# A change to a kernel

A Trainium2 kernel in raw Bass. Each change is traced through the code before it is run; then its result is given, and at the end why.

## The inputs

From the reference program:

~~~python
kernel_name = 'mk_gnn_resnorm_d2_gnn_r8_069c86'
~~~

The reference program's inputs, by name, type and shape:

~~~text
x: float32 [1250, 512]
src: int32 [21250]
dst: int32 [21250]
L0_gnn_W: float32 [512, 512]
L0_gnn_a: float32 [1024, 1]
L0_gnn_base_w: float32 [512, 512]
L0_gnn_spline_w: float32 [512, 512, 8]
L1_gnn_W1: float32 [512, 512]
L1_gnn_b1: float32 [512]
L1_gnn_W2: float32 [512, 512]
L1_gnn_b2: float32 [512]
L1_gnn_gamma: float32 [512]
L1_gnn_beta: float32 [512]
~~~

## The kernel

This version passes the check below. Parts that the changes do not touch are left out, as marked.

~~~python
import concourse.bass as bass
from concourse import mybir
from contextlib import ExitStack
F32 = mybir.dt.float32
R32 = mybir.dt.float32r
F16 = mybir.dt.float16
U16 = mybir.dt.uint16
I32 = mybir.dt.int32
ALU = mybir.AluOpType
ACT = mybir.ActivationFunctionType
AX = mybir.AxisListType
N = 1250
F = 512
P = 125
J = N // P
FT = F // 128
E = 21250
KC = E // P
CPB = KC // J
SLACK = 2
NB = 6
CH = 3
W = 418
NP = CH * W
EROWS = 85
EH = KC // EROWS
NS = 8
GRID_STEP = 2.0 / 5
GRID_0 = -3 * GRID_STEP - 1.0
SLOPE = 0.2
ABSENT = 1e30
EPS = 1e-5
HALF = J // 2
HW = HALF * P
STEPS = FT * (NS + 1)
IOTA = N + 2 * P
def at_least(eng, sem, value):
    if isinstance(value, int) and value <= 0:
        return
    eng.wait_ge(sem, value)
class CountingSemaphores:
    def __init__(self, sem, kind):
        self.onehot_ready = sem(kind + "_onehot_ready")
        self.chunks_summed = sem(kind + "_chunks_summed")
        self.block_taken = sem(kind + "_block_taken")
        self.staged = sem(kind + "_staged")
        self.turned = sem(kind + "_turned")
        self.turn_taken = sem(kind + "_turn_taken")
        self.masked = sem(kind + "_masked")
        self.max_ready = sem(kind + "_max_ready")
def pipeline(steps, *parts):
    for slot in range(-max(lead for lead, _ in parts), steps):
        for lead, part in parts:
            if 0 <= slot + lead < steps:
                part(slot + lead)
def gnn_kernel(nc, x, src, dst, W0, a0, base_w, spline_w, W1, b1, W2, b2, gamma, beta, out):
    ctx = ExitStack()
    with ctx:
        def keep(name, shape, dt):
            return ctx.enter_context(nc.sbuf_tensor(name, shape, dt))
        def region(name, size, *lives):
            made = []
            for life in lives:
                with ExitStack() as stack:
                    made += [stack.enter_context(nc.sbuf_tensor(*t)) for t in life]
            keep(name, [128, size // 4], F32)
            return made
        def sem(name):
            return ctx.enter_context(nc.semaphore(name))
        x_f = keep("x_f", [P, J, F], F32)
# ... lines 71 to 84 left out
        cols = keep("cols", [128, 4, FT], F32)
# ... lines 86 to 91 left out
        (e_i, e_f, a_row, dga, crc) = region(
            "place_0", 25088,
            [("e_i", [EROWS, 2, EH * P], I32), ("e_f", [EROWS, 2, EH * P], F32),
             ("a_row", [1, 2 * F], F32), ("dga", [128, 2, FT, 128], F32)],
            [("crc", [P, J, NP], U16)])
# ... lines 97 to 105 left out
        (ct, vb, ab, bb, sb_, w12, a1) = region(
            "place_2", 25088,
            [("ct", [P, J, NP], U16)],
            [("vb", [128, 2, HW], F32), ("ab", [128, 3, HW], F32), ("bb", [128, 2, HW], F32),
             ("sb_", [128, 3, HW], F32)],
            [("w12", [128, 2, FT, F], F32), ("a1", [128, FT, W], F32)])
        (pen, tm, t_b, wk, ph, pl, wh, wl, bh, bl, a1h, a1l, ch, ch2, cl) = region(
            "place_3", 20096,
            [("pen", [P, J, P], F32), ("tm", [P, J, P], F32), ("t_b", [P, NP], F32)],
            [("wk", [P, 5, W], F32), ("ph", [P, 2, W], R32), ("pl", [P, 2, W], R32)],
            [("wh", [128, 2, F], R32), ("wl", [128, 2, F], R32),
             ("bh", [128, 2, HW], R32), ("bl", [128, 2, HW], R32)],
            [("a1h", [128, FT, W], R32), ("a1l", [128, FT, W], R32),
             ("ch", [P, 2, W], R32), ("ch2", [P, W], R32), ("cl", [P, W], R32)])
        (s_b, zm_b, m_b, u_b, cb, hh, hl) = region(
            "place_4", 15072,
            [("s_b", [P, NP], F32), ("zm_b", [P, NP], F32), ("m_b", [P, NP], F32)],
            [("u_b", [128, 2, HW], F32), ("cb", [128, 3, HW], F32)],
            [("hh", [128, FT, W], R32), ("hl", [128, FT, W], R32)])
        (xh, xl, raw2, base2, raw3, base3, x1h, x1l) = region(
            "place_5", 40960,
            [("xh", [P, J, F], R32), ("xl", [P, J, F], R32)],
            [("raw2", [128, FT, 1024], F32), ("base2", [128, FT, 128], F32),
             ("raw3", [128, FT, 1024], F32), ("base3", [128, FT, 128], F32)],
            [("x1h", [P, J, F], R32), ("x1l", [P, J, F], R32)])
        (junk, wab, dgn, lob, hib, viol, agg, zt) = region(
            "place_6", 20096,
            [("junk", [128, 2, F], F32), ("wab", [P, 2, F], F32), ("dgn", [P, J, P], F32),
             ("lob", [P, KC + 18], F32), ("hib", [P, KC + 18], F32), ("viol", [P, KC + 2], F32)],
            [("agg", [128, FT, NP], F32)],
            [("zt", [128, FT, NP], F32)])
        raws = [raw0, raw1, raw2, raw3]
        bases = [base0, base1, base2, base3]
        ps = ctx.enter_context(nc.psum_tensor("ps", [128, 8, 512], F32))
        edges_in = sem("edges_in"); x_in = sem("x_in"); w_in = sem("w_in"); a_in = sem("a_in")
# ... lines 141 to 159 left out
        w_turned = sem("w_turned"); w_hi = sem("w_hi"); w_lo = sem("w_lo"); step_used = sem("step_used")
        added = sem("added"); ln_stat = sem("ln_stat"); ln_var = sem("ln_var"); ln_std = sem("ln_std")
        ln_rstd = sem("ln_rstd"); x1_ready = sem("x1_ready")
        x1_hi = sem("x1_hi"); x1_lo = sem("x1_lo"); mlp_hi = sem("mlp_hi"); mlp_lo = sem("mlp_lo")
        c_hi = sem("c_hi"); wide_hi = sem("wide_hi"); wide_lo = sem("wide_lo"); wide_used = sem("wide_used"); c_used = sem("c_used");
        h_hi = sem("h_hi"); h_lo = sem("h_lo"); m1_sum = sem("m1_sum"); a1_ready = sem("a1_ready")
# ... lines 166 to 170 left out
        PSW = [(3 * par, 3 * par + 3) for par in range(2)]
        def wide(par):
            return ps[0:P, PSW[par][0]:PSW[par][1], 0:W]
        def rows(t):
            return t.rearrange("p (c w) -> p c w", w=W)
        ROUNDS = ((0, 4), (4, 8), (8, J))
        TURN_AT = ((8, 10), (12, 14))
        def turn_block(pe, sems, b, r0, rounds, apart=1):
            at_least(pe, sems.staged, b + 1)
            for r in rounds:
                lo, hi = ROUNDS[r]
                bank = 6 + (r0 + r) % 2
                at_least(pe, sems.turn_taken, 3 * b + r - apart)
                for n, rt in enumerate(range(lo, hi)):
                    last = pe.transpose(ps[0:P, bank, n * P:(n + 1) * P], stage[:, rt * P:(rt + 1) * P],
                                        ident[0:P, 0:P])
                last.then_inc(sems.turned, 1)
        def take_block(act, sems, b, summed, par):
            at_least(act, sems.chunks_summed, summed)
            at_least(act, sems.turned, 3 * b)
            act.activation(rows(stage[:, :]), wide(par), ACT.Copy).then_inc(sems.staged, 1)
            act.activation(ct[:, bass.ds(b, 1), :].rearrange("p o (c w) -> p (o c) w", w=W), wide(par),
                           ACT.Copy).then_inc(sems.block_taken, 1)
        def take_turned(act, sems, b, r0):
            if isinstance(b, int) and b == 0:
                act.wait_ge(crc_padded, 1)
            for r, (lo, hi) in enumerate(ROUNDS):
                bank = 6 + (r0 + r) % 2
                at_least(act, sems.turned, 3 * b + r + 1)
                bankv = ps[0:P, bank, 0:(hi - lo) * P].rearrange("p (n c) -> p n c", c=P)
                act.activation(crc[:, lo:hi, bass.ds(b * P, P)], bankv, ACT.Copy)
                if r == 0:
                    at_least(act, sems.masked, b)
                act.activation(pen[:, lo:hi, :], bankv, ACT.Relu, bias=absent[0:P, :],
                               scale=-ABSENT).then_inc(sems.turn_taken, 1)
        def mask_block(pool, sems, b):
            at_least(pool, sems.turn_taken, 3 * (b + 1))
            at_least(pool, sems.max_ready, b)
            mask_tiles(pool, b, 0, J).then_inc(sems.masked, 1)
        def mask_tiles(eng, b, lo, hi):
            trow = t_b[:, bass.ds(b * P, P)].rearrange("p (o c) -> p o c", o=1).broadcast_to([P, hi - lo, P])
            return eng.tensor_tensor(tm[:, lo:hi, :], trow, pen[:, lo:hi, :], ALU.subtract)
        def max_block(dve, sems, b):
            at_least(dve, sems.masked, b + 1)
            dve.tensor_reduce(mxb[:, :, bass.ds(b, 1)], tm[:, :, :], AX.X, ALU.max).then_inc(sems.max_ready, 1)
        def chunk_free(b, m):
            if m >= NB:
                return CPB * b + m - NB + 3
            if isinstance(b, int) and b == 0:
                return (0, 0, 0, 0, 1, 2)[m]
            before = (12, 13, 14, 15, 16, 11)[m]
            return CPB * (b - 1) + before + 3
        def each_pair(eng, body):
            body(0, True, False)
            with eng.Fori(1, J // 2 - 1) as i:
                body(i, False, False)
            body(J // 2 - 1, False, True)
        ROW_BANKS = ((6, 7, 6), (0, 1, 2))
        LAST_BANKS = (6, 7, 0)
        LARGEST_BANKS = (1, 2, 5)
        SHARED = (9, 16)
        FIRST_SLOT = 4
        SUMMED = KC + SLACK
        def shared_count(b, m):
            return len(SHARED) * (b - 2) + SHARED.index(m) + 1
        def widths(c):
            return min(W, N - c * W)
        def chunk(c):
            return slice(c * W, (c + 1) * W)
        def diagonal(dve, diag, col, p, tiles):
            eye = ident[0:p, 0:p].rearrange("p (o c) -> p o c", o=1).broadcast_to([p, tiles, p])
            val = col.rearrange("p (t o) -> p t o", o=1).broadcast_to([p, tiles, p])
            return dve.tensor_tensor(diag, eye, val, ALU.mult)
        def layer_stats(dve, ready, stat, var, h):
            for j in range(h * HALF, (h + 1) * HALF):
                dve.wait_ge(ready, j + 1)
                dve.bn_stats(stats[:, j, :], x_f[:, j, :]).then_inc(stat, 1)
            for j in range(h * HALF, (h + 1) * HALF):
                dve.wait_ge(stat, j + 1)
                dve.bn_aggr(mv[:, j, :], stats[:, j, :]).then_inc(var, 1)
        def layer_std(act, var, std, h):
            act.wait_ge(var, (h + 1) * HALF)
            act.activation(rstd[:, h * HALF:(h + 1) * HALF], mv[:, h * HALF:(h + 1) * HALF, 1], ACT.Sqrt,
                           bias=eps[0:P, :]).then_inc(std, 1)
        def layer_scale(dve, std, step, ready, h):
            half = slice(h * HALF, (h + 1) * HALF)
            dve.wait_ge(std, h + 1)
            dve.reciprocal(rstd[:, half], rstd[:, half]).then_inc(step, 1)
            dve.wait_ge(step, h + 1)
            for j in range(h * HALF, (h + 1) * HALF):
                dve.tensor_scalar(x_f[:, j, :], x_f[:, j, :], mv[:, j, 0:1], rstd[:, j:j + 1],
                                  ALU.subtract, ALU.mult).then_inc(ready, 1)
        def skip_first(part):
            return lambda q: part(q) if q else None
        def spline(q):
            return q - q // (NS + 1) - 1
        def is_silu(q):
            return q % (NS + 1) == 0
        def each_block(eng, body):
            body(0)
            with eng.Fori(1, J - 1) as b:
                body(b)
        block = ctx.enter_context(nc.Block())
        @block.sync
        def _(sp):
# ... lines 276 to 278 left out
            sp.dma_start(w_st[:, :, :], W0.rearrange("(t p) o -> p t o", p=128)).then_inc(w_in, 16)
            sp.dma_start(x_f[:, :, :], x.rearrange("(j p) f -> p j f", p=P)).then_inc(x_in, 16)
            for i, v in enumerate((b1, b2, gamma, beta)):
                sp.dma_start(cols[:, i, :], v.rearrange("(t p) -> p t", p=128),
# ... lines 283 to 286 left out
            def load_raw(it):
                sp.dma_start(raws[it][:, :, :], sw[:, :, it * 1024:(it + 1) * 1024]).then_inc(raw_in[it], 16)
                sp.dma_start(bases[it][:, :, :], bw[:, :, it * 128:(it + 1) * 128]).then_inc(raw_in[it], 16)
# ... lines 290 to 294 left out
            load_raw(3)
            sp.wait_ge(basis_lo, 2 * STEPS)
            for i, v in enumerate((W1, W2)):
                sp.dma_start(w12[:, i, :, :], v.rearrange("(t p) o -> p t o", p=128)).then_inc(w12_in, 16)
            ov = out.rearrange("(j p) f -> p j f", p=P)
            for h in range(2):
                sp.wait_ge(out_ready, (h + 1) * HALF)
                sp.dma_start(ov[:, h * HALF:(h + 1) * HALF, :],
                             x_f[:, h * HALF:(h + 1) * HALF, :]).then_inc(stored, 16)
            sp.wait_ge(stored, 32)
        @block.gpsimd
        def _(pool):
# ... lines 307 to 326 left out
            def node_product(i, j, slot):
                at_least(pool, st_ready, (1 - i) * J + j - 1)
                pool.tensor_tensor(junk[0:P, slot:slot + 1, :], x_f[:, bass.ds(j, 1), :],
                                   wab[:, i:i + 1, :], ALU.mult).then_inc(product, 1)
# ... lines 331 to 335 left out
            pool.wait_ge(wa_wide, 1)
            pool.memset(crc[:, :, N:], 0).then_inc(crc_padded, 1)
            def pair(i, first, last):
                for par in range(2):
# ... lines 340 to 349 left out
                    pool.tensor_tensor(xl[:, bass.ds(b, 1), :], x_f[:, bass.ds(b, 1), :],
                                       xh[:, bass.ds(b, 1), :].bitcast(F32), ALU.subtract).then_inc(x_lo_ready, 1)
            each_pair(pool, pair)
            pool.wait_ge(flag_ready, 1)
# ... lines 354 to 357 left out
            def low_part(q):
                pool.wait_ge(p_hi, q + 1)
                at_least(pool, p_used, q - 1)
                pool.tensor_tensor(pl[:, q % 2, :], wk[:, q % 5, :], ph[:, q % 2, :].bitcast(F32),
                                   ALU.subtract).then_inc(p_lo, 1)
            pipeline(CH * J, (1, low_part))
            def basis_sum(q):
                if not is_silu(q):
                    pool.wait_ge(cubed, spline(q) + 1)
                    pool.tensor_tensor(sb_[:, q % 3, :], sb_[:, q % 3, :], bb[:, spline(q) % 2, :],
                                       ALU.add).then_inc(basis, 1)
            def basis_low(q):
                pool.wait_ge(basis_hi, q + 1)
                at_least(pool, step_used, q - 1)
                pool.tensor_tensor(bl[:, q % 2, :], sb_[:, q % 3, :], bh[:, q % 2, :].bitcast(F32),
                                   ALU.subtract).then_inc(basis_lo, 1)
            pipeline(2 * STEPS, (1, basis_low), (2, basis_sum))
            def hidden_low(c, t):
                pool.wait_ge(a1_hi, c * FT + t + 1)
                at_least(pool, m2_sum, c)
                pool.tensor_tensor(a1l[:, t, :], a1[:, t, :], a1h[:, t, :].bitcast(F32),
                                   ALU.subtract).then_inc(a1_lo, 1)
            for j in range(J):
                pool.wait_ge(x1_hi, j + 1)
                pool.tensor_tensor(x1l[:, j, :], x_f[:, j, :], x1h[:, j, :].bitcast(F32),
                                   ALU.subtract).then_inc(x1_lo, 1)
            for c in range(CH):
                for t in range(FT):
                    hidden_low(c, t)
        @block.scalar
        def _(act):
            act.wait_ge(consts, 4)
            act.activation(ones_r[:, :], ones[:, :], ACT.Copy).then_inc(consts_v, 1)
            act.wait_ge(wa_wide, 1)
            act.activation(wab[:, :, :], ps[0:P, 6:8, :], ACT.Copy).then_inc(wab_ready, 1)
            def node_sum(i, j, slot):
                act.wait_ge(product, (1 - i) * J + j + 1)
                act.activation(junk[0:P, slot, :], junk[0:P, slot, :], ACT.Copy,
                               accum_out=st[:, i, bass.ds(j, 1)]).then_inc(st_ready, 1)
            def take_row(i, row):
                for r, (lo, hi) in enumerate(ROUNDS):
                    act.wait_ge(st_wide, 3 * i + r + 1)
                    act.activation(row[:, lo * P:hi * P], ps[0:P, ROW_BANKS[i][r], 0:(hi - lo) * P], ACT.Copy)\
                       .then_inc(row_taken, 1)
                act.nop().then_inc(st_rows, 1)
            def onehot_src(b, m):
                k = CPB * b + m + SLACK
                if m != SHARED[0]:
                    act.wait_ge(onehot_act, shared_count(b, m) - 1)
                act.wait_ge(fast.chunks_summed, chunk_free(b, m))
                act.activation(off[:, :], iota[:, 0:NP], ACT.Abs, bias=ec[:, 0, bass.ds(k, 1)], scale=-1.0)\
                   .then_inc(off_ready, 1)
                act.wait_ge(off_ready, shared_count(b, m))
                act.activation(oh_src[:, m % NB, :], off[:, :], ACT.Relu, bias=ones[0:P, 0:1], scale=-1.0)\
                   .then_inc(onehot_act, 1)
# ... lines 413 to 439 left out
                def general_block(b):
                    take_block(act, slow, b, KC * (b + 1), 0)
                    take_turned(act, slow, b, 0)
# ... lines 443 to 450 left out
            def last_bank(r):
                lo, hi = ROUNDS[r]
                return ps[0:P, LAST_BANKS[r], 0:(hi - lo) * P].rearrange("p (n c) -> p n c", c=P)
            def last_counts(r):
                lo, hi = ROUNDS[r]
                act.activation(crc[:, lo:hi, (J - 1) * P:N], last_bank(r), ACT.Copy).then_inc(counts_ready, 1)
            def take_largest(r):
                lo, hi = ROUNDS[r]
                act.wait_ge(zm_wide, r + 1)
                act.activation(zm_b[:, lo * P:hi * P], ps[0:P, LARGEST_BANKS[r], 0:(hi - lo) * P], ACT.Copy)\
                   .then_inc(zm_row, 1)
            act.wait_ge(fast.masked, J - 1)
            for r, (lo, hi) in enumerate(ROUNDS):
                act.wait_ge(last_turned, r + 1)
                act.activation(pen[:, lo:hi, :], last_bank(r), ACT.Relu, bias=absent[0:P, :],
                               scale=-ABSENT).then_inc(pen_ready, 1)
            act.activation(rows(ct[:, J - 1, :]), wide(1), ACT.Copy).then_inc(last_taken, 1)
            take_largest(0)
            last_counts(0)
# ... lines 470 to 473 left out
            def high_part(q):
                act.wait_ge(p_ready, q + 1)
                at_least(act, p_used, q - 1)
                act.activation(ph[:, q % 2, :], wk[:, q % 5, :], ACT.Copy).then_inc(p_hi, 1)
            def exponential(q):
                act.wait_ge(shifted, q + 1)
                act.activation(wk[:, q % 5, :], wk[:, q % 5, :], ACT.Exp).then_inc(exped, 1)
            pipeline(CH * J, (1, high_part), (3, exponential))
            def distance(q):
                if not is_silu(q):
                    n = spline(q)
                    act.wait_ge(u_ready, n // NS + 1)
                    at_least(act, clipped, n - 1)
                    act.activation(vb[:, n % 2, :], u_b[:, n // NS % 2, :], ACT.Abs,
                                   bias=knot[:, n % NS:n % NS + 1]).then_inc(dist, 1)
            def square(q):
                at_least(act, basis_lo, q - 2)
                if is_silu(q):
                    g, it = q // STEPS, q % STEPS // (NS + 1)
                    act.activation(sb_[:, q % 3, :], agg[:, it, g * HW:(g + 1) * HW], ACT.Silu)\
                       .then_inc(silu_ready, 1)
                    return
                n = spline(q)
                act.wait_ge(clipped, n + 1)
                at_least(act, basis, n - 1)
                act.activation(sb_[:, q % 3, :], ab[:, n % 3, :], ACT.Square)
                act.activation(bb[:, n % 2, :], cb[:, n % 3, :], ACT.Square).then_inc(squared, 1)
            def weight_high(q):
                act.wait_ge(w_turned, q + 1)
                at_least(act, step_used, q - 1)
                act.activation(wh[:, q % 2, :], ps[:, 5 + q % 2, :], ACT.Copy).then_inc(w_hi, 1)
            def basis_high(q):
                if is_silu(q):
                    act.wait_ge(silu_ready, q // (NS + 1) + 1)
                else:
                    act.wait_ge(basis, spline(q) + 1)
                at_least(act, step_used, q - 1)
                act.activation(bh[:, q % 2, :], sb_[:, q % 3, :], ACT.Copy).then_inc(basis_hi, 1)
            Q = 2 * STEPS
            act.activation(spare[:, :], eps[:, :], ACT.Silu)
            act.wait_ge(p_used, CH * J)
            act.wait_ge(p_lo, CH * J)
# ... lines 516 to 518 left out
            basis_high(0)
            pipeline(Q, (1, skip_first(basis_high)), (1, skip_first(weight_high)), (3, skip_first(square)),
                     (5, distance),
                     (0, lambda q: layer_std(act, ln_var, ln_std, 0) if q == STEPS + 10 else None))
            layer_std(act, ln_var, ln_std, 1)
            def count_high(q):
                at_least(act, c_used, q - 1)
                act.activation(ch[:, q % 2, :], crc[:, q % J, chunk(q // J)], ACT.Copy).then_inc(c_hi, 1)
            def h_high(c):
                for t in range(FT):
                    act.wait_ge(c_used, (c + 1) * J)
                    at_least(act, m1_sum, c * FT)
                    act.activation(hh[:, t, :], ps[:, t, 0:W], ACT.Copy).then_inc(h_hi, 1)
            def hidden(c, t):
                act.wait_ge(m1_sum, c * FT + t + 1)
                at_least(act, a1_lo, (c - 1) * FT + t + 1)
                at_least(act, m2_sum, c * FT)
                act.activation(a1[:, t, :], ps[:, 4 + t, 0:W], ACT.Relu, bias=cols[:, 0, t:t + 1]).then_inc(a1_ready, 1)
            def hidden_high(c, t):
                act.wait_ge(a1_ready, c * FT + t + 1)
                act.activation(a1h[:, t, :], a1[:, t, :], ACT.Copy).then_inc(a1_hi, 1)
            def take_z(c):
                for t in range(FT):
                    act.wait_ge(m2_sum, c * FT + t + 1)
                    act.activation(zt[:, t, chunk(c)], ps[:, 4 + t, 0:W], ACT.Identity,
                                   bias=cols[:, 1, t:t + 1]).then_inc(z_ready, 1)
            def wide_counts_high(c):
                with act.If(general != 0):
                    for j in range(J):
                        at_least(act, wide_used, c * J + j)
                        act.activation(ch2[:, :], crc[:, j, chunk(c)], ACT.Copy).then_inc(wide_hi, 1)
                    act.nop()
            act.wait_ge(cols_in, 64)
            act.wait_ge(diag_added, J)
            for j in range(J):
                act.wait_ge(x1_ready, j + 1)
                if j == 0:
                    act.wait_ge(w_turned, Q)
                act.activation(x1h[:, j, :], x_f[:, j, :], ACT.Copy).then_inc(x1_hi, 1)
                count_high(j)
                if j in (3, 6):
                    i = (3, 6).index(j)
                    act.wait_ge(w12_in, 32)
                    act.activation((w1h, w2h)[i][:, :, :], w12[:, i, :, :], ACT.Copy).then_inc(mlp_hi, 1)
            wide_counts_high(0)
            h_high(0)
            for c in range(1, CH):
                for j in range(J):
                    count_high(c * J + j)
                    if 2 <= j < 2 + FT:
# ... lines 569 to 580 left out
            act.wait_ge(bn_var, FT)
            act.activation(bsc[:, :, 0], bmv[:, :, 1], ACT.Sqrt, bias=eps[:, :]).then_inc(bn_std, 1)
            act.wait_ge(bn_ready, 1)
            for t in range(2):
# ... lines 585 to 589 left out
        def _(dve):
# ... lines 591 to 621 left out
            def onehot(sems, k, slot, window, width, shared=False):
                if not shared:
                    dve.tensor_scalar(oh_src[:, slot, :], iota[:, 0:NP], ec[:, 0, bass.ds(k, 1)], None,
                                      ALU.is_equal)
                dve.tensor_scalar(oh_dst[:, slot, 0:width], iota[:, bass.ds(window * P, width)],
                                  ec[:, 1, bass.ds(k, 1)], None, ALU.is_equal).then_inc(sems.onehot_ready, 1)
# ... lines 628 to 652 left out
                def recount(b):
                    at_least(dve, slow.chunks_summed, KC * b)
                    onehot(slow, 0, 0, b, P)
                    with dve.Fori(1, KC) as k:
                        dve.wait_ge(slow.chunks_summed, KC * b + k)
                        onehot(slow, k, 0, b, P)
                def general_block(b):
                    recount(b)
                    max_block(dve, slow, b)
# ... lines 662 to 678 left out
            def softmax_maximum(r):
                cols_r = slice(ROUNDS[r][0] * P, NP if r == 2 else ROUNDS[r][1] * P)
                dve.wait_ge(zm_row, r + 1)
                dve.scalar_tensor_tensor(m_b[:, cols_r], zm_b[:, cols_r], SLOPE, zm_b[:, cols_r],
                                         ALU.mult, ALU.max).then_inc(m_row, 1)
            def lower(q):
                at_least(dve, p_lo, q - 4)
                dve.scalar_tensor_tensor(wk[:, q % 5, :], s_b[:, chunk(q // J)], st[:, 1, q % J:q % J + 1],
                                         zm_b[:, chunk(q // J)], ALU.add, ALU.min).then_inc(low, 1)
            def leak(q):
                if q == J:
                    dve.wait_ge(m_row, len(ROUNDS))
                dve.wait_ge(low, q + 1)
                dve.scalar_tensor_tensor(wk[:, q % 5, :], wk[:, q % 5, :], SLOPE, wk[:, q % 5, :],
                                         ALU.mult, ALU.max).then_inc(leaky, 1)
            def shift(q):
                dve.wait_ge(leaky, q + 1)
                dve.tensor_tensor(wk[:, q % 5, :], wk[:, q % 5, :], m_b[:, chunk(q // J)],
                                  ALU.subtract).then_inc(shifted, 1)
            def weigh(q):
                dve.wait_ge(exped, q + 1)
                dve.tensor_tensor(wk[:, q % 5, :], wk[:, q % 5, :], ct[:, q % J, chunk(q // J)],
                                  ALU.mult).then_inc(p_ready, 1)
            def position(n):
                at_least(dve, dist, NS * (n - 1))
                g, it = n // FT, n % FT
                dve.tensor_scalar(u_b[:, n % 2, :], agg[:, it, g * HW:(g + 1) * HW], 1.0 / GRID_STEP,
                                  -GRID_0 / GRID_STEP, ALU.mult, ALU.add).then_inc(u_ready, 1)
            def normalise(c):
                dve.wait_ge(den_sum, c + 1)
                dve.tensor_scalar(rden[:, :], ps[:, FT, 0:W], 0.5, None, ALU.max).then_inc(agg_ready, 1)
                dve.wait_ge(agg_ready, c * (FT + 1) + 1)
                dve.reciprocal(rden[:, :], rden[:, :]).then_inc(rden_ready, 1)
                dve.wait_ge(rden_ready, c + 1)
                dve.wait_ge(p_used, (c + 1) * J)
                for t in range(FT):
                    dve.tensor_tensor(agg[:, t, chunk(c)], ps[:, t, 0:W], rden[:, :], ALU.mult)\
                       .then_inc(agg_ready, 1)
                    if t == 0 and c == CH - 1:
                        position(0)
# ... lines 719 to 724 left out
            def clip(q):
                if not is_silu(q):
                    n = spline(q)
                    dve.wait_ge(dist, n + 1)
                    at_least(dve, cubed, n - 2)
                    dve.tensor_scalar(ab[:, n % 3, :], vb[:, n % 2, :], 2.0, 0.0, ALU.subtract, ALU.min)
                    dve.tensor_scalar(cb[:, n % 3, :], vb[:, n % 2, :], 1.0, 0.0, ALU.subtract, ALU.min)\
                       .then_inc(clipped, 1)
            def cube(q):
                if not is_silu(q):
                    n = spline(q)
                    dve.wait_ge(squared, n + 1)
                    dve.scalar_tensor_tensor(sb_[:, q % 3, :], sb_[:, q % 3, :], -1.0 / 6, ab[:, n % 3, :],
                                             ALU.mult, ALU.mult)
                    dve.scalar_tensor_tensor(bb[:, n % 2, :], bb[:, n % 2, :], 4.0 / 6, cb[:, n % 3, :],
                                             ALU.mult, ALU.mult).then_inc(cubed, 1)
            def weight_low(q):
                dve.wait_ge(w_hi, q + 1)
                dve.tensor_tensor(wl[:, q % 2, :], ps[:, 5 + q % 2, :], wh[:, q % 2, :].bitcast(F32),
                                  ALU.subtract).then_inc(w_lo, 1)
            def add_x(g):
                dve.wait_ge(step_used, (g + 1) * STEPS)
                for n in range(HALF):
                    j = g * HALF + n
                    dve.tensor_tensor(x_f[:, j, :], ps[0:P, n, :], x_f[:, j, :], ALU.add).then_inc(added, 1)
            Q = 2 * STEPS
            weight_low(0)
            def first_half(q):
                if q == STEPS - 1:
                    add_x(0)
                if 4 <= q < 4 + J:
                    rt = q - 4
                    dve.tensor_tensor(crc[:, rt, rt * P:(rt + 1) * P], crc[:, rt, rt * P:(rt + 1) * P],
                                      ident[0:P, 0:P], ALU.add).then_inc(diag_added, 1)
                if q == STEPS + 5:
                    layer_stats(dve, added, ln_stat, ln_var, 0)
                if q == STEPS + 12:
                    layer_scale(dve, ln_std, ln_rstd, x1_ready, 0)
            pipeline(Q, (2, cube), (4, clip), (1, skip_first(weight_low)),
                     (6, lambda q: position(q // (NS + 1)) if q and q % (NS + 1) == 0 else None), (0, first_half))
            add_x(1)
            layer_stats(dve, added, ln_stat, ln_var, 1)
            layer_scale(dve, ln_std, ln_rstd, x1_ready, 1)
            for i, (hi, lo) in enumerate(((w1h, w1l), (w2h, w2l))):
                dve.wait_ge(mlp_hi, i + 1)
                dve.tensor_tensor(lo[:, :, :], w12[:, i, :, :], hi[:, :, :].bitcast(F32), ALU.subtract)\
                   .then_inc(mlp_lo, 1)
            def batch_stats(c):
                for t in range(FT):
                    dve.wait_ge(z_ready, c * FT + t + 1)
                    dve.bn_stats(bstats[:, t, c, :], zt[:, t, c * W:c * W + widths(c)]).then_inc(bn_stat, 1)
            for c in range(CH):
                with dve.If(general != 0):
                    for j in range(J):
                        dve.wait_ge(wide_hi, c * J + j + 1)
                        at_least(dve, wide_used, c * J + j)
                        dve.tensor_tensor(cl[:, :], crc[:, j, chunk(c)], ch2[:, :].bitcast(F32),
                                          ALU.subtract).then_inc(wide_lo, 1)
                    dve.nop()
                for t in range(FT):
                    dve.wait_ge(h_hi, c * FT + t + 1)
                    dve.tensor_tensor(hl[:, t, :], ps[:, t, 0:W], hh[:, t, :].bitcast(F32), ALU.subtract)\
                       .then_inc(h_lo, 1)
                if c:
                    batch_stats(c - 1)
            batch_stats(CH - 1)
            dve.wait_ge(bn_stat, CH * FT)
# ... lines 792 to 795 left out
            dve.wait_ge(bn_step, 1)
            dve.tensor_tensor(bsc[:, :, 0], bsc[:, :, 0], cols[:, 2, :], ALU.mult).then_inc(bn_step, 1)
            dve.wait_ge(bn_step, 2)
            dve.tensor_tensor(bmv[:, :, 0], bmv[:, :, 0], bsc[:, :, 0], ALU.mult).then_inc(bn_step, 1)
            dve.wait_ge(bn_step, 3)
            dve.tensor_tensor(bsc[:, :, 1], cols[:, 3, :], bmv[:, :, 0], ALU.subtract).then_inc(bn_ready, 1)
            dve.wait_ge(bn_ready, 1)
            for t in range(2, FT):
# ... lines 804 to 814 left out
        def _(pe):
# ... lines 816 to 831 left out
            def spread_weights():
                for i in range(2):
                    pe.wait_ge(dga_ready, i + 1)
                    last = pe.matmul(ps[0:P, 6 + i, :], ones[:, 0:P],
                                     dga[:, i, :, :].rearrange("p t c -> p (t c)"), start=True, stop=True)
                last.then_inc(wa_wide, 1)
            def spread_row(i):
                pe.wait_ge(dgn_ready, i + 1)
                pe.wait_ge(*((fast.block_taken, J - 1) if i else (wab_ready, 1)))
                for r, (lo, hi) in enumerate(ROUNDS):
                    if i == 0:
                        at_least(pe, row_taken, r - 1)
                    pe.matmul(ps[0:P, ROW_BANKS[i][r], 0:(hi - lo) * P], ones[0:P, 0:P],
                              dgn[:, lo:hi, :].rearrange("p j c -> p (j c)"), start=True, stop=True)\
                      .then_inc(st_wide, 1)
            def count(slot, off, par, start, stop):
                for c in range(CH):
                    last = pe.matmul(ps[0:P, 3 * par + c, 0:W], oh_dst[:, slot, off:off + P],
                                     oh_src[:, slot, chunk(c)], start=start, stop=stop)
                return last
# ... lines 852 to 885 left out
                def recount(b, par):
                    pe.wait_ge(slow.onehot_ready, KC * b + 1)
                    count(0, 0, par, True, False).then_inc(slow.chunks_summed, 1)
                    with pe.Fori(1, KC - 1) as k:
                        pe.wait_ge(slow.onehot_ready, KC * b + k + 1)
                        count(0, 0, par, False, False).then_inc(slow.chunks_summed, 1)
                    pe.wait_ge(slow.onehot_ready, KC * (b + 1))
                    count(0, 0, par, False, True).then_inc(slow.chunks_summed, 1)
                def general_block(b):
                    at_least(pe, slow.block_taken, b)
                    recount(b, 0)
                    turn_block(pe, slow, b, 0, range(len(ROUNDS)), 0)
# ... lines 898 to 939 left out
            def turn_weight(q):
                it, c = q % STEPS // (NS + 1), q % (NS + 1) - 1
                at_least(pe, w_lo, q - 1)
                pe.wait_ge(raw_in[it], 32)
                for ot in range(FT):
                    if c >= 0:
                        w = raws[it][:, ot, :].rearrange("p (i c) -> p c i", c=NS)[:, c, :]
                    else:
                        w = bases[it][:, ot, :]
                    last = pe.transpose(ps[:, 5 + q % 2, ot * 128:(ot + 1) * 128], w, ident[:, :])
                last.then_inc(w_turned, 1)
            Q = 2 * STEPS
            turn_weight(0)
            for q in range(Q):
                if q + 1 < Q:
                    turn_weight(q + 1)
                pe.wait_ge(w_lo, q + 1)
                pe.wait_ge(basis_lo, q + 1)
                start, stop = q % STEPS == 0, q % STEPS == STEPS - 1
                for n in range(HALF):
                    if q == 0:
                        pe.wait_ge(agg_ready, CH * (FT + 1) if n < FT else (CH - 1) * (FT + 1) + 1)
                    if start and q:
                        pe.wait_ge(added, n + 1)
                    o, part = ps[0:P, n, :], slice(n * P, (n + 1) * P)
                    pe.matmul(o, bh[:, q % 2, part], wh[:, q % 2, :], start=start, stop=False)
                    pe.matmul(o, bh[:, q % 2, part], wl[:, q % 2, :], start=False, stop=False)
                    last = pe.matmul(o, bl[:, q % 2, part], wh[:, q % 2, :], start=False, stop=stop)
                last.then_inc(step_used, 1)
            def wide_counts(c):
                with pe.If(general != 0):
                    for j in range(J):
                        pe.wait_ge(wide_lo, c * J + j + 1)
                        for t in range(FT):
                            last = pe.matmul(ps[:, t, 0:W], x1h[:, j, t * 128:(t + 1) * 128], cl[:, :],
                                             start=False, stop=False)
                        last.then_inc(wide_used, 1)
                    pe.nop()
            def aggregate(c):
                for j in range(J):
                    q = c * J + j
                    if j == J - 1:
                        wide_counts(c)
                    pe.wait_ge(c_hi, q + 1)
                    pe.wait_ge(x1_lo, j + 1)
                    for t in range(FT):
                        if j == 0:
                            at_least(pe, h_lo, (c - 1) * FT + t + 1)
                            if c == 0 and t == 0:
                                pe.wait_ge(added, J)
                        o, part = ps[:, t, 0:W], slice(t * 128, (t + 1) * 128)
                        pe.matmul(o, x1h[:, j, part], ch[:, q % 2, :], start=j == 0, stop=False)
                        last = pe.matmul(o, x1l[:, j, part], ch[:, q % 2, :], start=False, stop=j == J - 1)
                    last.then_inc(c_used, 1)
            def layer(c, w_high, w_low, in_high, in_low, in_ready, taken, summed):
                for o_t in range(FT):
                    taken(o_t)
                    o = ps[:, 4 + o_t, 0:W]
                    for t in range(FT):
                        if o_t == 0:
                            pe.wait_ge(in_ready, c * FT + t + 1)
                        part = slice(o_t * 128, (o_t + 1) * 128)
                        pe.matmul(o, w_high[:, t, part], in_high[:, t, :], start=t == 0, stop=False)
                        pe.matmul(o, w_high[:, t, part], in_low[:, t, :], start=False, stop=False)
                        last = pe.matmul(o, w_low[:, t, part], in_high[:, t, :], start=False, stop=t == FT - 1)
                    last.then_inc(summed, 1)
            def hidden_layer(c):
                layer(c, w1h, w1l, hh, hl, h_lo,
                      lambda t: at_least(pe, z_ready, (c - 1) * FT + t + 1), m1_sum)
            def output_layer(c):
                layer(c, w2h, w2l, a1h, a1l, a1_lo,
                      lambda t: at_least(pe, a1_ready, c * FT + t + 1), m2_sum)
            aggregate(0)
            pe.wait_ge(mlp_lo, 1)
            hidden_layer(0)
            pe.wait_ge(mlp_lo, 2)
            for c in range(1, CH):
                aggregate(c)
                output_layer(c - 1)
                hidden_layer(c)
            output_layer(CH - 1)
            pe.wait_ge(z_normed, FT)
# ... lines 1022 to 1027 left out
_INS = ["x", "src", "dst", "L0_gnn_W", "L0_gnn_a", "L0_gnn_base_w", "L0_gnn_spline_w", "L1_gnn_W1", "L1_gnn_b1",
        "L1_gnn_W2", "L1_gnn_b2", "L1_gnn_gamma", "L1_gnn_beta"]
def kernel(**inputs):
# ... lines 1031 to 1036 left out
    for name in _INS:
        a = _np.ascontiguousarray(inputs[name])
        arrays[f"in_{name}"] = a
        args.append(nc.dram_tensor(f"in_{name}", a.shape, _mybir.dt.from_np(a.dtype), kind="ExternalInput").ap())
    args.append(nc.dram_tensor("out_0", (N, F), _mybir.dt.float32, kind="ExternalOutput").ap())
# ... lines 1042 to 1045 left out
~~~

## The check

Each version is built for the chip and then run in the instruction-level simulator with its race detector on. The run must end, and the outputs must be finite and agree with the reference within bounds. A version can fail by a data race, a semaphore race, a deadlock, NaN or inf, wrong values, a read of memory that it has not written, or a refusal by the build. The simulator fills memory that was never written with NaN and refuses most reads of bytes that still belong to an earlier tile.

## Change 1, to the kernel above

~~~diff
--- before.py
+++ after.py
@@ -109,31 +109,36 @@
             [("vb", [128, 2, HW], F32), ("ab", [128, 3, HW], F32), ("bb", [128, 2, HW], F32),
              ("sb_", [128, 3, HW], F32)],
             [("w12", [128, 2, FT, F], F32), ("a1", [128, FT, W], F32)])
-        (pen, tm, t_b, wk, ph, pl, wh, wl, bh, bl, a1h, a1l, ch, ch2, cl) = region(
+        (pen, tm, t_b, wk, ph, pl, wh, wl, bh, bl, a1h, a1l, ch1, ch_wide, cl, ch0) = region(
             "place_3", 20096,
             [("pen", [P, J, P], F32), ("tm", [P, J, P], F32), ("t_b", [P, NP], F32)],
             [("wk", [P, 5, W], F32), ("ph", [P, 2, W], R32), ("pl", [P, 2, W], R32)],
             [("wh", [128, 2, F], R32), ("wl", [128, 2, F], R32),
              ("bh", [128, 2, HW], R32), ("bl", [128, 2, HW], R32)],
-            [("a1h", [128, FT, W], R32), ("a1l", [128, FT, W], R32),
-             ("ch", [P, 2, W], R32), ("ch2", [P, W], R32), ("cl", [P, W], R32)])
+            [("a1h", [128, FT, W], R32), ("a1l", [128, FT, W], R32), ("ch1", [P, W], R32),
+             ("ch_wide", [P, W], R32), ("cl", [P, W], R32), ("ch0", [P, W], R32)])
+        ch = [ch0, ch1]
         (s_b, zm_b, m_b, u_b, cb, hh, hl) = region(
             "place_4", 15072,
             [("s_b", [P, NP], F32), ("zm_b", [P, NP], F32), ("m_b", [P, NP], F32)],
             [("u_b", [128, 2, HW], F32), ("cb", [128, 3, HW], F32)],
             [("hh", [128, FT, W], R32), ("hl", [128, FT, W], R32)])
-        (xh, xl, raw2, base2, raw3, base3, x1h, x1l) = region(
+        (xh, xl, raw2, base2, base3, raw3, x1_parts) = region(
             "place_5", 40960,
             [("xh", [P, J, F], R32), ("xl", [P, J, F], R32)],
             [("raw2", [128, FT, 1024], F32), ("base2", [128, FT, 128], F32),
-             ("raw3", [128, FT, 1024], F32), ("base3", [128, FT, 128], F32)],
-            [("x1h", [P, J, F], R32), ("x1l", [P, J, F], R32)])
+             ("base3", [128, FT, 128], F32), ("raw3", [128, FT, 1024], F32)],
+            [("x1_parts", [P, 2, 2, HALF, F], R32)])
         (junk, wab, dgn, lob, hib, viol, agg, zt) = region(
             "place_6", 20096,
             [("junk", [128, 2, F], F32), ("wab", [P, 2, F], F32), ("dgn", [P, J, P], F32),
              ("lob", [P, KC + 18], F32), ("hib", [P, KC + 18], F32), ("viol", [P, KC + 2], F32)],
             [("agg", [128, FT, NP], F32)],
             [("zt", [128, FT, NP], F32)])
+        def x1_high(j):
+            return x1_parts[:, j // HALF, 0, j % HALF, :]
+        def x1_low(j):
+            return x1_parts[:, j // HALF, 1, j % HALF, :]
         raws = [raw0, raw1, raw2, raw3]
         bases = [base0, base1, base2, base3]
         ps = ctx.enter_context(nc.psum_tensor("ps", [128, 8, 512], F32))
@@ -227,6 +232,9 @@
             body(J // 2 - 1, False, True)
         ROW_BANKS = ((6, 7, 6), (0, 1, 2))
         LAST_BANKS = (6, 7, 0)
+        H_BANKS = (7, 6, 5, 4)
+        ADD_ORDER = (range(HALF), (HALF - 1, *range(HALF - 1)))
+        SPLIT_AT = STEPS + (FT - 1) * (NS + 1) + 1
         LARGEST_BANKS = (1, 2, 5)
         SHARED = (9, 16)
         FIRST_SLOT = 4
@@ -242,8 +250,8 @@
             val = col.rearrange("p (t o) -> p t o", o=1).broadcast_to([p, tiles, p])
             return dve.tensor_tensor(diag, eye, val, ALU.mult)
         def layer_stats(dve, ready, stat, var, h):
+            dve.wait_ge(ready, (h + 1) * HALF)
             for j in range(h * HALF, (h + 1) * HALF):
-                dve.wait_ge(ready, j + 1)
                 dve.bn_stats(stats[:, j, :], x_f[:, j, :]).then_inc(stat, 1)
             for j in range(h * HALF, (h + 1) * HALF):
                 dve.wait_ge(stat, j + 1)
@@ -371,16 +379,19 @@
                 at_least(pool, step_used, q - 1)
                 pool.tensor_tensor(bl[:, q % 2, :], sb_[:, q % 3, :], bh[:, q % 2, :].bitcast(F32),
                                    ALU.subtract).then_inc(basis_lo, 1)
-            pipeline(2 * STEPS, (1, basis_low), (2, basis_sum))
+            def split_x1(j):
+                pool.wait_ge(x1_hi, j + 1)
+                pool.tensor_tensor(x1_low(j), x_f[:, j, :], x1_high(j).bitcast(F32),
+                                   ALU.subtract).then_inc(x1_lo, 1)
+            pipeline(2 * STEPS, (1, basis_low), (2, basis_sum),
+                     (0, lambda q: split_x1(q - SPLIT_AT) if 0 <= q - SPLIT_AT < HALF else None))
             def hidden_low(c, t):
                 pool.wait_ge(a1_hi, c * FT + t + 1)
                 at_least(pool, m2_sum, c)
                 pool.tensor_tensor(a1l[:, t, :], a1[:, t, :], a1h[:, t, :].bitcast(F32),
                                    ALU.subtract).then_inc(a1_lo, 1)
-            for j in range(J):
-                pool.wait_ge(x1_hi, j + 1)
-                pool.tensor_tensor(x1l[:, j, :], x_f[:, j, :], x1h[:, j, :].bitcast(F32),
-                                   ALU.subtract).then_inc(x1_lo, 1)
+            for j in range(HALF, J):
+                split_x1(j)
             for c in range(CH):
                 for t in range(FT):
                     hidden_low(c, t)
@@ -509,6 +520,10 @@
                     act.wait_ge(basis, spline(q) + 1)
                 at_least(act, step_used, q - 1)
                 act.activation(bh[:, q % 2, :], sb_[:, q % 3, :], ACT.Copy).then_inc(basis_hi, 1)
+            def x1_high_part(j):
+                act.wait_ge(x1_ready, j + 1)
+                act.wait_ge(w_turned, SPLIT_AT if j < HALF else Q)
+                act.activation(x1_high(j), x_f[:, j, :], ACT.Copy).then_inc(x1_hi, 1)
             Q = 2 * STEPS
             act.activation(spare[:, :], eps[:, :], ACT.Silu)
             act.wait_ge(p_used, CH * J)
@@ -519,49 +534,53 @@
             basis_high(0)
             pipeline(Q, (1, skip_first(basis_high)), (1, skip_first(weight_high)), (3, skip_first(square)),
                      (5, distance),
-                     (0, lambda q: layer_std(act, ln_var, ln_std, 0) if q == STEPS + 10 else None))
-            layer_std(act, ln_var, ln_std, 1)
+                     (0, lambda q: layer_std(act, ln_var, ln_std, 0) if q == STEPS + 10 else None),
+                     (0, lambda q: x1_high_part(q - SPLIT_AT) if 0 <= q - SPLIT_AT < HALF else None))
             def count_high(q):
                 at_least(act, c_used, q - 1)
-                act.activation(ch[:, q % 2, :], crc[:, q % J, chunk(q // J)], ACT.Copy).then_inc(c_hi, 1)
+                act.activation(ch[q % 2][:, :], crc[:, q % J, chunk(q // J)], ACT.Copy).then_inc(c_hi, 1)
             def h_high(c):
                 for t in range(FT):
                     act.wait_ge(c_used, (c + 1) * J)
                     at_least(act, m1_sum, c * FT)
-                    act.activation(hh[:, t, :], ps[:, t, 0:W], ACT.Copy).then_inc(h_hi, 1)
+                    act.activation(hh[:, t, :], ps[:, H_BANKS[t], 0:W], ACT.Copy).then_inc(h_hi, 1)
             def hidden(c, t):
                 act.wait_ge(m1_sum, c * FT + t + 1)
                 at_least(act, a1_lo, (c - 1) * FT + t + 1)
                 at_least(act, m2_sum, c * FT)
-                act.activation(a1[:, t, :], ps[:, 4 + t, 0:W], ACT.Relu, bias=cols[:, 0, t:t + 1]).then_inc(a1_ready, 1)
+                act.activation(a1[:, t, :], ps[:, t, 0:W], ACT.Relu, bias=cols[:, 0, t:t + 1]).then_inc(a1_ready, 1)
             def hidden_high(c, t):
                 act.wait_ge(a1_ready, c * FT + t + 1)
                 act.activation(a1h[:, t, :], a1[:, t, :], ACT.Copy).then_inc(a1_hi, 1)
             def take_z(c):
                 for t in range(FT):
                     act.wait_ge(m2_sum, c * FT + t + 1)
-                    act.activation(zt[:, t, chunk(c)], ps[:, 4 + t, 0:W], ACT.Identity,
+                    act.activation(zt[:, t, chunk(c)], ps[:, t, 0:W], ACT.Identity,
                                    bias=cols[:, 1, t:t + 1]).then_inc(z_ready, 1)
             def wide_counts_high(c):
                 with act.If(general != 0):
                     for j in range(J):
                         at_least(act, wide_used, c * J + j)
-                        act.activation(ch2[:, :], crc[:, j, chunk(c)], ACT.Copy).then_inc(wide_hi, 1)
+                        act.activation(ch_wide[:, :], crc[:, j, chunk(c)], ACT.Copy).then_inc(wide_hi, 1)
                     act.nop()
             act.wait_ge(cols_in, 64)
             act.wait_ge(diag_added, J)
-            for j in range(J):
-                act.wait_ge(x1_ready, j + 1)
-                if j == 0:
-                    act.wait_ge(w_turned, Q)
-                act.activation(x1h[:, j, :], x_f[:, j, :], ACT.Copy).then_inc(x1_hi, 1)
+            def mlp_high(i):
+                act.wait_ge(w12_in, 32)
+                act.activation((w1h, w2h)[i][:, :, :], w12[:, i, :, :], ACT.Copy).then_inc(mlp_hi, 1)
+            count_high(0)
+            act.wait_ge(step_used, Q)
+            for j in range(1, HALF):
                 count_high(j)
-                if j in (3, 6):
-                    i = (3, 6).index(j)
-                    act.wait_ge(w12_in, 32)
-                    act.activation((w1h, w2h)[i][:, :, :], w12[:, i, :, :], ACT.Copy).then_inc(mlp_hi, 1)
+            layer_std(act, ln_var, ln_std, 1)
+            for j in range(HALF, J):
+                x1_high_part(j)
+                count_high(j)
+                if j == HALF + 2:
+                    mlp_high(0)
             wide_counts_high(0)
             h_high(0)
+            mlp_high(1)
             for c in range(1, CH):
                 for j in range(J):
                     count_high(c * J + j)
@@ -744,7 +763,7 @@
                                   ALU.subtract).then_inc(w_lo, 1)
             def add_x(g):
                 dve.wait_ge(step_used, (g + 1) * STEPS)
-                for n in range(HALF):
+                for n in ADD_ORDER[g]:
                     j = g * HALF + n
                     dve.tensor_tensor(x_f[:, j, :], ps[0:P, n, :], x_f[:, j, :], ALU.add).then_inc(added, 1)
             Q = 2 * STEPS
@@ -765,10 +784,12 @@
             add_x(1)
             layer_stats(dve, added, ln_stat, ln_var, 1)
             layer_scale(dve, ln_std, ln_rstd, x1_ready, 1)
-            for i, (hi, lo) in enumerate(((w1h, w1l), (w2h, w2l))):
+            def mlp_low(i):
+                hi, lo = ((w1h, w1l), (w2h, w2l))[i]
                 dve.wait_ge(mlp_hi, i + 1)
                 dve.tensor_tensor(lo[:, :, :], w12[:, i, :, :], hi[:, :, :].bitcast(F32), ALU.subtract)\
                    .then_inc(mlp_lo, 1)
+            mlp_low(0)
             def batch_stats(c):
                 for t in range(FT):
                     dve.wait_ge(z_ready, c * FT + t + 1)
@@ -778,14 +799,16 @@
                     for j in range(J):
                         dve.wait_ge(wide_hi, c * J + j + 1)
                         at_least(dve, wide_used, c * J + j)
-                        dve.tensor_tensor(cl[:, :], crc[:, j, chunk(c)], ch2[:, :].bitcast(F32),
+                        dve.tensor_tensor(cl[:, :], crc[:, j, chunk(c)], ch_wide[:, :].bitcast(F32),
                                           ALU.subtract).then_inc(wide_lo, 1)
                     dve.nop()
                 for t in range(FT):
                     dve.wait_ge(h_hi, c * FT + t + 1)
-                    dve.tensor_tensor(hl[:, t, :], ps[:, t, 0:W], hh[:, t, :].bitcast(F32), ALU.subtract)\
+                    dve.tensor_tensor(hl[:, t, :], ps[:, H_BANKS[t], 0:W], hh[:, t, :].bitcast(F32), ALU.subtract)\
                        .then_inc(h_lo, 1)
-                if c:
+                if c == 0:
+                    mlp_low(1)
+                else:
                     batch_stats(c - 1)
             batch_stats(CH - 1)
             dve.wait_ge(bn_stat, CH * FT)
@@ -971,7 +994,7 @@
                     for j in range(J):
                         pe.wait_ge(wide_lo, c * J + j + 1)
                         for t in range(FT):
-                            last = pe.matmul(ps[:, t, 0:W], x1h[:, j, t * 128:(t + 1) * 128], cl[:, :],
+                            last = pe.matmul(ps[:, H_BANKS[t], 0:W], x1_high(j)[:, t * 128:(t + 1) * 128], cl[:, :],
                                              start=False, stop=False)
                         last.then_inc(wide_used, 1)
                     pe.nop()
@@ -986,15 +1009,17 @@
                         if j == 0:
                             at_least(pe, h_lo, (c - 1) * FT + t + 1)
                             if c == 0 and t == 0:
-                                pe.wait_ge(added, J)
-                        o, part = ps[:, t, 0:W], slice(t * 128, (t + 1) * 128)
-                        pe.matmul(o, x1h[:, j, part], ch[:, q % 2, :], start=j == 0, stop=False)
-                        last = pe.matmul(o, x1l[:, j, part], ch[:, q % 2, :], start=False, stop=j == J - 1)
+                                pe.wait_ge(w_lo, Q)
+                            if c == 0 and t == FT - 1:
+                                pe.wait_ge(added, HALF + 1)
+                        o, part = ps[:, H_BANKS[t], 0:W], slice(t * 128, (t + 1) * 128)
+                        pe.matmul(o, x1_high(j)[:, part], ch[q % 2][:, :], start=j == 0, stop=False)
+                        last = pe.matmul(o, x1_low(j)[:, part], ch[q % 2][:, :], start=False, stop=j == J - 1)
                     last.then_inc(c_used, 1)
             def layer(c, w_high, w_low, in_high, in_low, in_ready, taken, summed):
                 for o_t in range(FT):
                     taken(o_t)
-                    o = ps[:, 4 + o_t, 0:W]
+                    o = ps[:, o_t, 0:W]
                     for t in range(FT):
                         if o_t == 0:
                             pe.wait_ge(in_ready, c * FT + t + 1)
@@ -1011,10 +1036,12 @@
                       lambda t: at_least(pe, a1_ready, c * FT + t + 1), m2_sum)
             aggregate(0)
             pe.wait_ge(mlp_lo, 1)
+            pe.wait_ge(added, J)
             hidden_layer(0)
-            pe.wait_ge(mlp_lo, 2)
             for c in range(1, CH):
                 aggregate(c)
+                if c == 1:
+                    pe.wait_ge(mlp_lo, 2)
                 output_layer(c - 1)
                 hidden_layer(c)
             output_layer(CH - 1)
~~~

### Trace

1. Hunks in the diff's order.
   - place_3: `ch`/`ch2` become `ch1, ch_wide, cl, ch0`.
   - place_5: `base3` now precedes `raw3`, and `x1h`/`x1l` become `x1_parts`, reached through `x1_high`/`x1_low`.
   - New constants `H_BANKS`, `ADD_ORDER`, `SPLIT_AT`.
   - `layer_stats` waits once for the whole half.
   - gpsimd: `split_x1` for j<5 moves into the basis pipeline.
   - scalar: `x1_high_part`; `layer_std(1)`, `mlp_high` and the `count_high` calls are reordered; banks 0..3 and `H_BANKS` are swapped in.
   - vector: add order, `mlp_low(1)` moved after the first `hl` loop, `hl` banks.
   - tensor: banks, waits `w_lo, Q`, `added, HALF + 1`, `added, J`, and a later `mlp_lo, 2`.

2. Bytes of place_3. The old life is wh 0..4096, wl ..8192, bh ..13192, bl ..18192. The new life is a1h 0..6688, a1l ..13376, ch1 ..15048, ch_wide ..16720, cl ..18392, ch0 ..20064, below 20096. Does per-tensor rounding break this? Rounding to 16 gives 13376 + 4·1680 = 20096, an exact fit. Rounding to 32 gives 13376 + 4·1696 = 20160, with ch0's data ending at 20136, inside place_4. Under that rounding the unchanged layout would already have put cl's end at 20104, past its region. No printed line shows that raw allocation rounds to 32. This stays an unproven risk.

3. ch0 is written before `act.wait_ge(step_used, Q)`. Do bytes 18392..20064 meet live data? bl ends at 18192, and the earlier lives pen/tm/t_b (15016) and wk/ph/pl (15048) end lower still. `count_high(0)` therefore touches nothing the spline step uses, and its source crc is covered by `act.wait_ge(diag_added, J)`. ch1 (13376..15048) overlaps bl, but `count_high(1)` comes after step_used 72, when the tensor engine's last read of bl is complete. ch_wide, cl and a1h come later still.

4. place_5. raw2 0..16384, base2 ..18432, base3 ..20480, raw3 20480..36864. x1_parts has 20480 bytes per half: half 0 covers raw2, base2 and base3, and half 1 covers raw3. SPLIT_AT = 36 + 27 + 1 = 64. `w_turned >= 64` means turns 0..63 are done. Turn 63 has 63 % 36 = 27, so it=3 and c=-1, which is base3, its last use. raw2 ends at turn 62 and base2 at turn 54. Writing half 0 is safe, and half 1 waits for Q = 72. The pool's x1_low follows x1_hi, so it inherits the wait. `load_raw(3)` still covers 18432..36864 in total, so its left-out guard protects the same range as before.

5. Can the waits inside the pipelines stall? At scalar slot 64 the order is basis_high(65), weight_high(65), square(67), distance(69), then x1_high_part(0). weight_high(65) already waits for w_turned 66, so the wait for 64 adds nothing. x1_ready 1 comes from `layer_scale` at vector slot 48, whose ln_std comes from scalar slot 46. square(67) needs basis_lo 65 (pool slot 63) and basis 58, which is q=65 and also pool slot 63. So the scalar engine reaches x1_high_part without needing pool slot 64's split. The pool's split_x1(0) waits for x1_hi 1 behind basis_low(65) and basis_sum(66), whose producers are earlier. The last split is slot 68, below 72, so all five are issued and `range(HALF, J)` supplies the rest in order.

6. x_f hazards: split_x1 and x1_high_part read rows 0..4 while `add_x(1)` writes rows 5..9. Rows 0..4 are last written by `layer_scale(0)`, signalled by x1_ready. Disjoint.

7. add_x order. For g=0 the order is 0..4, which matches the tensor engine's `pe.wait_ge(added, n + 1)` at q=36. For g=1 the order is 4,0,1,2,3, so count 6 means bank 4 has been read and count 10 means all have. Does an index-based wait in layer_stats break? `dve.wait_ge(ready, (h + 1) * HALF)` takes the whole half first (5, then 10), so the permutation cannot expose an unadded row.

8. Banks of aggregate(0): t=0..3 use 7, 6, 5, 4. Banks 5 and 6 were turn targets read by weight_high and weight_low; `pe.wait_ge(w_lo, Q)` covers the vector reads, and weight_low waited on w_hi, covering the scalar reads. Bank 7 is not used by the spline stage; its earlier readers precede that stage's waits. Bank 4 waits for added 6. Meanwhile vector reads banks 0..3 for rows 5..8, which are different banks, so there is no collision of the kind the Trainium skill's PSUM page describes. Groups of the four t lie in four separate banks, so each `start=j == 0` clears only its own.

9. Banks 0..3 in the MLP. hidden_layer(0) is preceded by `pe.wait_ge(added, J)`, so add_x's reads are done. output_layer(0) writes bank o_t after a1_ready o_t+1, the scalar read of that bank in `hidden`. hidden_layer(1) waits z_ready o_t+1, the `take_z` read. `hidden` and `take_z` both read `ps[:, t, 0:W]`, matching `o = ps[:, o_t, 0:W]`. h_high and hl read `H_BANKS[t]`, hl after h_hi t+1, and aggregate(1) restarts each bank after h_lo t+1. Every changed printed reader agrees.

10. Scalar/tensor/vector cycle around j. Scalar count_high(1..4) need c_used up to 3, that is aggregate j=0..2, needing c_hi 1..3, x1_lo 1..3 and added 6; added comes from add_x(1), which needs only step_used. layer_std(1) then needs layer_stats(1) after added 10, with nothing owed by scalar. layer_scale(1) gives x1_ready 6..10. x1_high_part(5), then count_high(5) with c_used 4: ready. At j=9, c_used 8 needs x1_lo 8, from the pool's later split loop. No cycle.

11. mlp order. mlp_high(0) at j=7 follows w_turned Q and w12_in 32. Vector mlp_low(0) waits mlp_hi 1, then proceeds to the optional wide part and hl. mlp_high(1) follows h_high(0), which needs only c_used 10. mlp_low(1) follows hl(0). The tensor engine waits mlp_lo 2 only after aggregate(1), before the first use of w2h/w2l in output_layer(0). aggregate(1) needs count_high(10..) after mlp_high(1), and h_lo, already given. The placement of w1h..w2l is left out; their writes still follow the last weight turn. w12 is not overwritten by a1 (16384 onward).

12. Wide branch: tensor wide_counts(0) sits before c_hi 10; wide_hi follows scalar's x1_high(9), and wide_lo follows vector's mlp_low(0), which needs only scalar j=7. x1_high(j) slices are [P,128] as before, and ch_wide is written before cl reads it. Closed by `dve.wait_ge(wide_hi, c * J + j + 1)`.

13. Operands: x1_high(j) is a [P, F] view with unit last step, in float32r for the matmul and bitcast for the subtraction, as before in kind. Names resolve: region returns x1_parts last in place_5 and ch0 last in place_3, and `Q` exists before x1_high_part runs. The left-out tail (569 to 580, 1022 to 1027) might touch banks; the tensor tail follows z_normed.

14. No fault is established. The riskiest new accesses are aggregate into bank 4 during add_x(1), closed by `pe.wait_ge(added, HALF + 1)` with the reordered ADD_ORDER, and the early half-0 split over base3, closed by w_turned 64. The remaining doubt is allocation rounding behind ch0 and the unseen lines. The forecast is a pass.

Verdict before the run: it passes the check (chance of passing: 80 in 100).

### Result

The version failed with a data race.

~~~text
RaceCondition: Single-core race (core 0)
WRITE(ch0) without proper synchronization with prior op WRITE(hh) which is Activation instruction #582, but this WRITE is only synchronized with Activation instructions through #581.
Prior Instruction I-2364 : ACT Activation wait:S[c_used]>=10 out=[dt.float32r@hh_set:[[1672, 128], [1, 418]]] in=[dt.float32@ps_set+3584:[[4096, 128], [1, 418]], 0, 1, 0] func=ActivationFunctionType.Copy  update:S[h_hi]++1
Current Instruction I-2374 : ACT Activation wait:S[c_used]>=9 out=[dt.float32r@ch0_set:[[418, 125], [1, 418]]] in=[dt.uint16@crc_set+418:[[12540, 125], [1, 418]], 0, 1, 0] func=ActivationFunctionType.Copy  update:S[c_hi]++1
~~~

## Trying a fix

Step 2 computed it but left it unproven: under 32-byte rounding `ch0` ends at 20136, past 20096. Its q=10 write (`crc` offset 418, `c_used` 9) therefore meets `hh`'s t=0 write from `ps` bank 7. One tensor for all four buffers removes the padding, ending at 20064.

~~~diff
--- before.py
+++ after.py
@@ -110,5 +110,5 @@
              ("sb_", [128, 3, HW], F32)],
             [("w12", [128, 2, FT, F], F32), ("a1", [128, FT, W], F32)])
-        (pen, tm, t_b, wk, ph, pl, wh, wl, bh, bl, a1h, a1l, ch1, ch_wide, cl, ch0) = region(
+        (pen, tm, t_b, wk, ph, pl, wh, wl, bh, bl, a1h, a1l, ch_parts) = region(
             "place_3", 20096,
             [("pen", [P, J, P], F32), ("tm", [P, J, P], F32), ("t_b", [P, NP], F32)],
@@ -116,6 +116,7 @@
             [("wh", [128, 2, F], R32), ("wl", [128, 2, F], R32),
              ("bh", [128, 2, HW], R32), ("bl", [128, 2, HW], R32)],
-            [("a1h", [128, FT, W], R32), ("a1l", [128, FT, W], R32), ("ch1", [P, W], R32),
-             ("ch_wide", [P, W], R32), ("cl", [P, W], R32), ("ch0", [P, W], R32)])
+            [("a1h", [128, FT, W], R32), ("a1l", [128, FT, W], R32),
+             ("ch_parts", [P, 4, W], R32)])
+        ch1, ch_wide, cl, ch0 = [ch_parts[:, i, :] for i in range(4)]
         ch = [ch0, ch1]
         (s_b, zm_b, m_b, u_b, cb, hh, hl) = region(
~~~

The packed tensor spans 13376 to 20064, so no count buffer reaches `hh`. `ch0` starts at 18392, while `bl`, even with `bh` rounded to 5024, ends at 18216, so the early `count_high(0)` stays safe. The buffers become views that are sliced again, as `x1_high(j)` already is. The run stopped at q=10, so a later fault, perhaps in the left-out scalar lines or tail, could still appear; the printed waits show none. Chance of passing: 87 in 100.

The patched version passed the check.

The run confirms that packing the four buffers clears the reported race; the patched version was not run on a chip. It cures the fault by removing the shared bytes, adds no wait and gives up no part of the change. `cl`, whose padded layout before change 1 ended at 20104, past 20096, was already inside `place_3` after change 1 moved it ahead of `ch0`, and the packing keeps it there; no run is shown to have exercised `general != 0`.

## Why change 1 failed

A reserved region holds a life only if the sum of its separately padded tensors fits; the 32-byte step is inferred, and the repair's success fits it. Before the change the two halves of `ch` were one tensor placed ahead of `ch2` and `cl`, well inside the region.

A chip can be harmed (not run): nothing keeps `count_high(10)` from overwriting `hh` values before `hidden_layer(0)` has read them.

The trace in hindsight. Step 2 went wrong. It had the right figure and set it aside: "No printed line shows that raw allocation rounds to 32". Its supporting argument also failed, though its figure for the unchanged layout was right: the old `ch`, 3344 bytes, pads to 3360, so `ch2` starts at 16736, `cl` at 18432, and `cl`'s data runs 8 bytes over the reservation. But `cl` is written only under `general != 0`, so that overhang may never have run, and the old kernel's pass did not speak against 32-byte rounding. The change put `ch0`, written on every run, in last place and added 32 bytes by splitting `ch`. Step 2 did not ask whether the last tensor's writes execute. Step 3 repeated the unpadded "bytes 18392..20064" and compared only within `place_3`, never with `place_4`'s `hh`. In the patched version those bytes are the true ones.

To carry over. When a hand-sized region gains separately allocated tensors, add up each life with every tensor padded, compare with the reserved size, and see whether any tensor can reach into the next region. A pass with an overhang that only a conditional branch touches does not show that the layout fits.
